# A change to a kernel

A Trainium2 kernel in Tile for eight cores. Each change is traced through the code before it is run; then its result is given, and at the end why.

## The inputs

From the reference program:

~~~python
kernel_name = 'mk_decoder_preln_d1_seqx_r4_e86fe8'
~~~

The reference program's inputs, by name, type and shape, before any split over the cores:

~~~text
x: bfloat16 [16, 256, 512]
fside_S2_0: bfloat16 [256]
ctx_2048: bfloat16 [16, 256, 512]
L0_attn_w_qkv: bfloat16 [1536, 512]
L0_attn_w_proj: bfloat16 [512, 512]
L0_xattn_k: bfloat16 [32, 512]
L0_ffn_gate_w: bfloat16 [512, 1536]
L0_ffn_up_w: bfloat16 [512, 1536]
L0_ffn_down_w: bfloat16 [1536, 512]
L0_ffn_gate_scale: bfloat16 [1536]
L0_ffn_up_scale: bfloat16 [1536]
L0_ffn_down_scale: bfloat16 [512]
~~~

## The kernel

This version passes the check below. Lines that stand in the diff are not repeated here, as marked.

~~~python
import concourse.bass as bass
import concourse.tile as tile
from concourse import mybir
BF = mybir.dt.bfloat16
F32 = mybir.dt.float32
U16 = mybir.dt.uint16
OP = mybir.AluOpType
AF = mybir.ActivationFunctionType
AX = mybir.AxisListType
GROUP = [list(range(8))]
MAGIC = 12582912.0
SCALE = 32.0 ** -0.5
NEG = -9000000000000000.0
EPS = 1e-5
def input_shard_spec():
    cores = ("core_a", "core_b", "hbm")
    return {
        "x": (cores, None, None),
        "ctx_2048": (cores, None, None),
        "L0_ffn_gate_w": (None, cores),
        "L0_ffn_up_w": (None, cores),
        "L0_ffn_down_w": (None, cores),
        "L0_ffn_gate_scale": (cores,),
        "L0_ffn_up_scale": (cores,),
        "L0_ffn_down_scale": (cores,),
    }
def rev(ap):
    (ps, pn), (s, n) = ap.ap
    return bass.AP(tensor=ap.tensor, offset=ap.offset + s * (n - 1), ap=[[ps, pn], [-s, n]])
def kernel(tc, ins, outs):
    nc = tc.nc
    V, S, G, PE, SP = nc.vector, nc.scalar, nc.gpsimd, nc.tensor, nc.sync
    x, ctx, skip = ins["x"], ins["ctx_2048"], ins["fside_S2_0"]
    wqkv, wproj, kf = ins["L0_attn_w_qkv"], ins["L0_attn_w_proj"], ins["L0_xattn_k"]
    gw, uw, dw = ins["L0_ffn_gate_w"], ins["L0_ffn_up_w"], ins["L0_ffn_down_w"]
    out = outs[0]
    from contextlib import ExitStack
    with ExitStack() as es:
        const = es.enter_context(tc.sbuf_pool(name="const", bufs=1))
        work = es.enter_context(tc.sbuf_pool(name="work", bufs=2))
        small = es.enter_context(tc.sbuf_pool(name="small", bufs=4))
        prep_es = ExitStack()
        prep = prep_es.enter_context(tc.sbuf_pool(name="prep", bufs=1))
        psum = es.enter_context(tc.tile_pool(name="psum", bufs=2, space=bass.MemoryType.PSUM))
        dram = es.enter_context(tc.tile_pool(name="dram", bufs=1, space=bass.MemoryType.DRAM))
        def ps(tag, shape, dt=F32):
            t = psum.tile([128, 512], F32, name="ps_" + tag, tag=tag, bufs=1 if tag in "xm" else 2)
            n = 1
            for s in shape[1:]:
                n *= s
            a = t[:]
            if dt == BF:
                a = a.bitcast(BF)
            a = a[:, 0:n]
            if len(shape) == 3:
                a = a.rearrange("p (a b) -> p a b", a=shape[1])
            elif len(shape) == 4:
# ... lines 58 to 209 stand in the diff
        G.memset(va[:, :, :, :, 32:33], 1.0)
        res = const.tile([128, 4, 512], F32, name="res")
        def ln_apply(src, tag):
            st = small.tile([128, 6], F32, name="st")
            mv = small.tile([128, 2], F32, name="mv")
            V.bn_stats(st[:], src)
            V.bn_aggr(mv[:], st[:])
            rs = small.tile([128, 1], F32, name="rs")
            V.tensor_scalar(out=rs[:], in0=mv[:, 1:2], scalar1=EPS, scalar2=None, op0=OP.add)
            G.tensor_tensor(out=rs[:], in0=rs[:], in1=mhalf[:, 0:1], op=OP.pow)
            nb = small.tile([128, 1], F32, name="nb")
            V.tensor_scalar(out=nb[:], in0=mv[:, 0:1], scalar1=-1.0, scalar2=rs[:], op0=OP.mult, op1=OP.mult)
            y = work.tile([128, 512], BF, name="ln_" + tag)
            S.activation(out=y[:], in_=src, func=AF.Identity, bias=nb[:], scale=rs[:])
            return y
        def qkv_steps(t):
            def qk(which, dst, sc, c2, tag):
                p = ps(tag, [128, 2, 256])
                for ci in range(2):
                    o = which * 512 + (c2 + ci) * 128
                    for kc in range(4):
                        PE.matmul(p[:, ci, :], lhsT=wT[:, kc, o:o + 128], rhs=xqT[:, kc, t].rearrange("p b n -> p (b n)"), start=(kc == 0), stop=(kc == 3))
                S.activation(out=dst[:, c2:c2 + 2, t].rearrange("p c b n -> p c (b n)"), in_=p, func=AF.Copy, scale=sc)
            def vv(b, tag):
                p = ps(tag, [128, 16, 32])
                for kc in range(4):
                    PE.matmul(p.rearrange("p h d -> p (h d)"), lhsT=xqT[:, kc, t, b, :], rhs=wT[:, kc, 1024:1536], start=(kc == 0), stop=(kc == 3))
                V.tensor_scalar(out=va[:, t, b, :, 0:32], in0=p, scalar1=swt[:, 0:1], scalar2=None, op0=OP.mult)
            return [lambda: qk(0, qT, sswq[:], 0, "y"), lambda: qk(0, qT, sswq[:], 2, "y"),
                    lambda: qk(1, kT, swt[:, 0:1], 0, "y"), lambda: qk(1, kT, swt[:, 0:1], 2, "y"),
                    lambda: vv(0, "x"), lambda: vv(1, "m")]
        def attn_steps(t, aT):
            nu = t + 1
            nchunk = 4 // nu
            units = [(b, u) for b in range(2) for u in range(nu)]
            st = {}
            def scores(k, g):
                b, u = units[k]
                if g == 0:
                    nm = work.tile([128, 128], BF, name="nm")
                    G.memset(nm[:], 0.0)
                    st[k] = {"nm": nm}
                gs = slice(32 * g, 32 * g + 32)
                sp = ps("s", [128, nchunk, nu, 128])
                PE.matmul(sp[:, :, t, :], lhsT=ident[:], rhs=mask[:, 0:nchunk, :], start=True, stop=False, skip_group_check=True)
                for ci in range(nchunk):
                    PE.matmul(sp[:, ci], lhsT=qT[gs, u * nchunk + ci, t, b, :], rhs=kT[gs, u * nchunk + ci, 0:nu, b, :], start=False, stop=(ci == nchunk - 1), skip_group_check=True)
                V.tensor_reduce(out=st[k]["nm"][:, 32 * g + u * nchunk:32 * g + (u + 1) * nchunk], in_=sp.rearrange("p c k m -> p c (k m)"), axis=AX.X, op=OP.max, negate=True)
            def negmax(k):
                nmp = ps("e", [128, 128], BF)
                PE.transpose(nmp, st[k]["nm"][:], ident[:])
                st[k]["nmT"] = work.tile([128, 128], BF, name="nmT")
                V.tensor_copy(st[k]["nmT"][:], nmp)
                st[k]["pT"] = work.tile([128, 4, nchunk, nu, 128], BF, name="pT")
            def probs(k, g):
                b, u = units[k]
                gs = slice(32 * g, 32 * g + 32)
                pT, nmT = st[k]["pT"], st[k]["nmT"]
                sp = ps("e", [128, nchunk, nu, 128])
                for ci in range(nchunk):
                    c = u * nchunk + ci
                    for mb in range(nu):
                        PE.matmul(sp[:, ci, mb], lhsT=kT[gs, c, mb, b, :], rhs=qT[gs, c, t, b, :], start=True, stop=False, skip_group_check=True)
                        PE.matmul(sp[:, ci, mb], lhsT=sel[gs, c, :], rhs=nmT[gs, :], start=False, stop=True, skip_group_check=True)
                S.activation(out=pT[:, g], in_=sp, func=AF.Exp)
                G.affine_select(out=pT[:, g, :, t, :], in_=pT[:, g, :, t, :], pattern=[[0, nchunk], [1, 128]], compare_op=OP.is_ge, fill=0.0, base=0, channel_multiplier=-1)
            def pvs(k, half):
                b, u = units[k]
                if u == 0 and half == 0:
                    st["av", b] = work.tile([128, 16, 32], F32, name="av")
                h0 = (u * nchunk + half * 2) * 4
                p = ps("e", [128, 8, 33])
                for hi in range(8):
                    c, g = (h0 + hi) // 4, (h0 + hi) % 4
                    for mb in range(nu):
                        PE.matmul(p[:, hi, :], lhsT=st[k]["pT"][:, g, c - u * nchunk, mb, :], rhs=va[:, mb, b, h0 + hi, :], start=(mb == 0), stop=(mb == nu - 1))
                rc = small.tile([128, 8, 1], F32, name="rc")
                V.reciprocal(rc[:], p[:, :, 32:33])
                V.tensor_tensor(out=st["av", b][:, h0:h0 + 8, :], in0=p[:, :, 0:32], in1=rc[:].to_broadcast([128, 8, 32]), op=OP.mult)
            def finish(b):
                avf = st["av", b][:].rearrange("p h d -> p (h d)")
                dq = small.tile([128, 1], F32, name="dq")
                V.tensor_reduce(out=dq[:], in_=avf, axis=AX.X, op=OP.max, apply_absolute_value=True)
                V.tensor_scalar(out=dq[:], in0=dq[:], scalar1=1e-5, scalar2=1.0 / 127.0, op0=OP.max, op1=OP.mult)
                mu = small.tile([128, 1], F32, name="mu")
                V.reciprocal(mu[:], dq[:])
                V.tensor_scalar(out=avf, in0=avf, scalar1=mu[:], scalar2=MAGIC, op0=OP.mult, op1=OP.add)
                aq = work.tile([128, 512], BF, name="aq")
# ... lines 298 to 304 stand in the diff
                steps.append(lambda: f(*a))
            for g in range(4):
                add(scores, 0, g)
            add(negmax, 0)
            for k in range(n):
                for g in range(4):
                    if k + 1 < n:
                        add(scores, k + 1, g)
                    add(probs, k, g)
                if k + 1 < n:
                    add(negmax, k + 1)
                for half in range(nchunk // 2):
                    add(pvs, k, half)
                if units[k][1] == nu - 1:
                    add(finish, units[k][0])
            return steps
        def proj_steps(t, aT, vT, us):
            def pj(hh):
# ... lines 323 to 329 stand in the diff
                v = ln_apply(res[:, q, :], "v")
                pb = ps("m", [128, 4, 128], BF)
                transposes(pb, v[:], permI[:])
# ... lines 333 to 347 stand in the diff
                q = t * 2 + hh
                st = {}
                def kvs(a, hh=hh, q=q, st=st):
                    if a == 0:
                        st["kv"] = late.tile([128, 4, 64, 16], BF, name="kv")
# ... lines 353 to 375 stand in the diff
                    steps.append(lambda a=a, f=kvs: f(a))
# ... lines 377 to 382 stand in the diff
                    steps.append(lambda h=h, f=zsum: f(h))
                steps.append(resid)
            return steps
        def ffn_steps(t):
            st = {}
            def ln3(hh):
                if hh == 0:
                    st["yT"] = late.tile([128, 4, 2, 128], BF, name="yT")
                    st["hT"] = late.tile([128, 12, 256], BF, name="hT")
                    st["fo"] = late.tile([128, 2, 512], BF, name="fo")
                y = ln_apply(res[:, t * 2 + hh, :], "y")
                pb = ps("m", [128, 4, 128], BF)
                transposes(pb, y[:], ident[:])
                S.copy(out=st["yT"][:, :, hh, :], in_=pb)
            def gu(c2, w):
                p = ps("se"[w], [128, 2, 256])
                for ci in range(2):
                    for kc in range(4):
                        PE.matmul(p[:, ci, :], lhsT=gut[:, :, (w * 4 + kc) * 12 + c2 + ci], rhs=st["yT"][:, kc].rearrange("p h n -> p (h n)"), start=(kc == 0), stop=(kc == 3))
                if w == 0:
                    st["sg"] = work.tile([128, 2, 256], F32, name="sg")
                    S.activation(out=st["sg"][:], in_=p, func=AF.Silu)
                else:
                    V.tensor_tensor(out=st["hT"][:, c2:c2 + 2, :], in0=p, in1=st["sg"][:], op=OP.mult)
            def down(hh, part):
                if part == 0:
                    st["d"] = ps("y", [128, 512])
                for c in range(part * 4, part * 4 + 4):
                    PE.matmul(st["d"], lhsT=st["hT"][:, c, hh * 128:(hh + 1) * 128], rhs=dwt[:, c], start=(c == 0), stop=(c == 11))
                if part == 2:
                    V.tensor_tensor(out=st["fo"][:, hh, :], in0=st["d"], in1=res[:, t * 2 + hh, :], op=OP.add)
            def send():
                stage_out(t, st["fo"])
            steps = [lambda: ln3(0), lambda: ln3(1)]
            for c2 in range(0, 12, 2):
                for w in range(2):
                    steps.append(lambda c2=c2, w=w: gu(c2, w))
            for hh in range(2):
                for part in range(3):
                    steps.append(lambda hh=hh, part=part: down(hh, part))
# ... lines 423 to 429 stand in the diff
            ov = out[:, :, :].rearrange("(r b) d l -> b d r l", b=2)
# ... lines 431 to 454 stand in the diff
~~~

## The check

Each version is built for the chip and then run in the instruction-level simulator with its race detector on. The run must end, and the outputs must be finite and agree with the reference within bounds. A version can fail by a data race, a semaphore race, a deadlock, NaN or inf, wrong values, a read of memory that it has not written, or a refusal by the build. The simulator fills memory that was never written with NaN and refuses most reads of bytes that still belong to an earlier tile. Tile gives a tile its slot at its first write; tiles of one tag take their slots in the order in which the code first writes them, while other ready work may be reordered; a deadlock over slots is found when the kernel is built. The race detector takes semaphore waits and drains, with what follows from them, as order. Queue order serves between TensorE's matmuls and transposes, except in the row-tile case below; on another engine it does not order a compute instruction's write after an earlier compute instruction's read, whatever the distance. It also counts as data races, when nothing orders them, two engines on one PSUM bank and 32-partition quadrant, reads included; two matmuls from different row tiles of one tiling mode into one bank and quadrant; and two Pool instructions in which different Q7 cores both read or both write the same 16 partitions, the cores being counted from each operand's start partition. A wait on an engine's compute instruction covers its earlier compute instructions. Most reads of SBUF or PSUM bytes last written under another tensor's name are refused, padding included.

## Change 1, to the kernel above

~~~diff
--- before.py
+++ after.py
@@ -58,152 +58,199 @@
                 a = a.rearrange("p (a b c) -> p a b c", a=shape[1], b=shape[2])
             return a
         xn = prep.tile([128, 2, 2, 512], BF, name="xn")
-        wraw = prep.tile([128, 16, 512], BF, name="wraw")
+        wraw = prep.tile([128, 12, 512], BF, name="wraw")
         wv = wqkv[:, :].rearrange("(o p) c -> p o c", p=128)
+        for b in range(2):
+            SP.dma_start(out=xn[:, 0, b, :], in_=x[b, 0:128, :])
         for q in range(6):
             (S if q % 2 == 0 else SP).dma_start(out=wraw[:, 2 * q:2 * q + 2, :], in_=wv[:, 2 * q:2 * q + 2, :])
         for b in range(2):
-            SP.dma_start(out=xn[:, :, b, :], in_=x[b].rearrange("(t p) c -> p t c", p=128))
-        SP.dma_start(out=wraw[:, 12:16, :], in_=wproj[:, :].rearrange("(o p) c -> p o c", p=128))
-        kr = prep.tile([32, 640], BF, name="kr")
-        kl = prep.tile([32, 512], BF, name="kl")
-        SP.dma_start(out=kl[:], in_=kf[:, :])
-        xp = const.tile([128, 4, 512], BF, name="xp")
-        cp = const.tile([128, 4, 512], BF, name="cp")
-        skp = const.tile([128, 4], BF, name="skp")
-        for b in range(2):
-            SP.dma_start(out=cp[b * 64:(b + 1) * 64], in_=ctx[b].rearrange("(q p) c -> p q c", p=64))
-        fraw = prep.tile([128, 3, 768], BF, name="fraw")
-        SP.dma_start(out=fraw[:, 0, :].rearrange("p (k n) -> p k n", k=4), in_=gw[:, :].rearrange("(k p) n -> p k n", p=128))
-        SP.dma_start(out=fraw[:, 1, :].rearrange("p (k n) -> p k n", k=4), in_=uw[:, :].rearrange("(k p) n -> p k n", p=128))
-        SP.dma_start(out=fraw[:, 2, :], in_=dw[:, :].rearrange("(p k) n -> p (k n)", k=12))
-        fsc = prep.tile([128, 2, 192], BF, name="fsc")
-        SP.dma_start(out=fsc[:, 0, :], in_=ins["L0_ffn_gate_scale"][:].unsqueeze(0).to_broadcast([128, 192]))
-        SP.dma_start(out=fsc[:, 1, :], in_=ins["L0_ffn_up_scale"][:].unsqueeze(0).to_broadcast([128, 192]))
-        dsc = prep.tile([128, 64], BF, name="dsc")
-        SP.dma_start(out=dsc[:], in_=ins["L0_ffn_down_scale"][:].unsqueeze(0).to_broadcast([128, 64]))
-        for b in range(2):
-            SP.dma_start(out=xp[b * 64:(b + 1) * 64], in_=x[b].rearrange("(q p) c -> p q c", p=64))
-        with nc.allow_non_contiguous_dma(reason="small vectors"):
-            for b in range(2):
-                SP.dma_start(out=skp[b * 64:(b + 1) * 64, :], in_=skip[:].rearrange("(q p) -> p q", p=64))
-        kpad = dram.tile([32, 640], BF, name="kpad")
-        V.memset(kr[:, 512:640], 0.0)
-        V.tensor_copy(rev(kr[:, 0:512]), kl[:])
-        SP.dma_start(out=kpad[:], in_=kr[:])
+            SP.dma_start(out=xn[:, 1, b, :], in_=x[b, 128:256, :])
         ones = const.tile([128, 128], BF, name="ones")
         V.memset(ones[:], 1.0)
         ident = const.tile([128, 128], BF, name="ident")
         G.affine_select(out=ident[:], in_=ones[:], pattern=[[-1, 128]], compare_op=OP.is_equal, fill=0.0, base=0, channel_multiplier=1)
-        permI = const.tile([128, 128], BF, name="permI")
-        for b in range(2):
-            V.tensor_copy(permI[:].rearrange("p (j b h) -> p b h j", j=8, h=8, b=2)[:, b], ident[:].rearrange("p (b h j) -> p b h j", b=2, h=8, j=8)[:, b])
-        zer = prep.tile([128, 4, 128], BF, name="zer")
-        V.memset(zer[:], 0.0)
+        mhalf = const.tile([128, 4], F32, name="mhalf")
+        V.memset(mhalf[:], -0.5)
         mask = const.tile([128, 4, 128], BF, name="mask")
-        G.affine_select(out=mask[:], in_=zer[:], pattern=[[0, 4], [-1, 128]], compare_op=OP.is_ge, fill=NEG, base=0, channel_multiplier=1)
+        G.memset(mask[:], 0.0)
+        G.affine_select(out=mask[:], in_=mask[:], pattern=[[0, 4], [-1, 128]], compare_op=OP.is_ge, fill=NEG, base=0, channel_multiplier=1)
         sel = const.tile([128, 4, 128], BF, name="sel")
         for g in range(4):
             G.affine_select(out=sel[32 * g:32 * g + 32], in_=ones[32 * g:32 * g + 32, :].unsqueeze(1).to_broadcast([32, 4, 128]), pattern=[[-1, 4], [0, 128]], compare_op=OP.is_equal, fill=0.0, base=0, channel_multiplier=1)
-        red = prep.tile([128, 2, 8], BF, name="red")
-        with nc.allow_low_precision(reason="0/1 sums"):
-            V.tensor_reduce(out=red[:].rearrange("p b j -> p j b"), in_=ident[:].rearrange("p (i j b) -> p j b i", i=8, j=8), axis=AX.X, op=OP.add)
-        zsel = const.tile([128, 8, 2, 8, 8], BF, name="zsel")
-        G.memset(zsel[:], 0.0)
-        for h in range(8):
-            G.tensor_copy(zsel[:, h, :, h, :], red[:])
-        red2 = prep.tile([128, 16], BF, name="red2")
-        with nc.allow_low_precision(reason="0/1 sums"):
-            V.tensor_reduce(out=red2[:], in_=ident[:].rearrange("p (q j) -> p q j", j=8), axis=AX.X, op=OP.add)
-        skf = const.tile([128, 4], F32, name="skf")
-        V.tensor_copy(skf[:], skp[:])
-        bsk = const.tile([128, 4, 16, 8], BF, name="bsk")
-        for q in range(4):
-            V.tensor_scalar(out=bsk[:, q], in0=red2[:].unsqueeze(2).to_broadcast([128, 16, 8]), scalar1=skf[:, q:q + 1], scalar2=None, op0=OP.mult)
-        mhalf = const.tile([128, 4], F32, name="mhalf")
-        V.memset(mhalf[:], -0.5)
         swt = const.tile([128, 2], F32, name="swt")
         isw = const.tile([128, 2], F32, name="isw")
         sswq = const.tile([128, 1], F32, name="sswq")
         wT = const.tile([128, 4, 2048], BF, name="wT")
-        for wi, (lo, hi, cnt) in enumerate(((0, 12, 1536 * 512.0), (12, 16, 512 * 512.0))):
-            pt = ps("x", [128, 512])
-            for q in range(lo, hi, 4):
-                wabs = prep.tile([128, 4, 512], BF, name="wabs", bufs=2)
-                V.tensor_scalar(out=wabs[:].bitcast(U16), in0=wraw[:, q:q + 4].bitcast(U16), scalar1=0x7FFF, scalar2=None, op0=OP.bitwise_and)
-                for o in range(q, q + 4):
-                    PE.matmul(pt, lhsT=ones[:], rhs=wabs[:, o - q, :], start=(o == lo), stop=(o == hi - 1))
+        def wsum(pt, wabs, src, first, last):
+            n = src.shape[1]
+            V.tensor_scalar(out=wabs.bitcast(U16), in0=src.bitcast(U16), scalar1=0x7FFF, scalar2=None, op0=OP.bitwise_and)
+            for o in range(n):
+                PE.matmul(pt, lhsT=ones[:], rhs=wabs[:, o, :], start=(first and o == 0), stop=(last and o == n - 1))
+        def wscale(pt, wi, cnt):
             tot = small.tile([128, 1], F32, name="tot")
             V.tensor_reduce(out=tot[:], in_=pt, axis=AX.X, op=OP.add)
             V.tensor_scalar(out=swt[:, wi:wi + 1], in0=tot[:], scalar1=1.0 / cnt, scalar2=1e-5, op0=OP.mult, op1=OP.max)
             V.reciprocal(isw[:, wi:wi + 1], swt[:, wi:wi + 1])
             if wi == 0:
                 V.tensor_scalar(out=sswq[:], in0=swt[:, 0:1], scalar1=SCALE, scalar2=None, op0=OP.mult)
-            for q in range(lo, hi, 2):
-                V.tensor_scalar(out=wraw[:, q:q + 2], in0=wraw[:, q:q + 2], scalar1=isw[:, wi:wi + 1], scalar2=192.0, op0=OP.mult, op1=OP.add)
-                V.tensor_scalar(out=wraw[:, q:q + 2], in0=wraw[:, q:q + 2], scalar1=193.0, scalar2=191.0, op0=OP.min, op1=OP.max)
-                for o in range(q, q + 2):
-                    pb = ps("sye"[o % 3], [128, 4, 128], BF)
-                    for kc in range(4):
-                        PE.transpose(pb[:, kc, :], wraw[:, o, kc * 128:(kc + 1) * 128], ident[:])
-                    if o % 2 == 0:
-                        S.activation(out=wT[:, :, o * 128:(o + 1) * 128], in_=pb, func=AF.Copy, bias=-192.0)
-                    else:
-                        V.tensor_scalar(out=wT[:, :, o * 128:(o + 1) * 128], in0=pb, scalar1=-192.0, scalar2=None, op0=OP.add)
-        xqT = const.tile([128, 4, 2, 2, 128], BF, name="xqT")
-        mv1 = const.tile([128, 4, 2], F32, name="mv1")
-        am1 = const.tile([128, 4], F32, name="am1")
-        xc = prep.tile([128, 4, 512], F32, name="xc")
-        for q in range(4):
-            st = small.tile([128, 6], F32, name="st")
-            V.bn_stats(st[:], xn[:, q // 2, q % 2, :])
-            V.bn_aggr(mv1[:, q, :], st[:])
-            V.tensor_scalar(out=xc[:, q], in0=xn[:, q // 2, q % 2, :], scalar1=mv1[:, q, 0:1], scalar2=None, op0=OP.subtract)
-            V.tensor_reduce(out=am1[:, q:q + 1], in_=xc[:, q], axis=AX.X, op=OP.max, apply_absolute_value=True)
-        rs1 = const.tile([128, 4], F32, name="rs1")
-        V.tensor_scalar(out=rs1[:], in0=mv1[:, :, 1], scalar1=EPS, scalar2=None, op0=OP.add)
-        G.tensor_tensor(out=rs1[:], in0=rs1[:], in1=mhalf[:], op=OP.pow)
-        dq1 = const.tile([128, 4], F32, name="dq1")
-        V.tensor_mul(dq1[:], am1[:], rs1[:])
-        V.tensor_scalar(out=dq1[:], in0=dq1[:], scalar1=1e-5, scalar2=1.0 / 127.0, op0=OP.max, op1=OP.mult)
-        mu1 = const.tile([128, 4], F32, name="mu1")
-        V.reciprocal(mu1[:], dq1[:])
-        V.tensor_mul(mu1[:], mu1[:], rs1[:])
+        def ternary(src, wi, o0, tags, onv):
+            n = src.shape[1]
+            V.tensor_scalar(out=src, in0=src, scalar1=isw[:, wi:wi + 1], scalar2=192.0, op0=OP.mult, op1=OP.add)
+            V.tensor_scalar(out=src, in0=src, scalar1=193.0, scalar2=191.0, op0=OP.min, op1=OP.max)
+            for o in range(n):
+                pb = ps(tags[(o0 + o) % len(tags)], [128, 4, 128], BF)
+                for kc in range(4):
+                    PE.transpose(pb[:, kc, :], src[:, o, kc * 128:(kc + 1) * 128], ident[:])
+                dst = wT[:, :, (o0 + o) * 128:(o0 + o + 1) * 128]
+                if onv(o0 + o):
+                    V.tensor_scalar(out=dst, in0=pb, scalar1=-192.0, scalar2=None, op0=OP.add)
+                else:
+                    S.activation(out=dst, in_=pb, func=AF.Copy, bias=-192.0)
         def transposes(dst, src, idn):
             for a in range(4):
                 PE.transpose(dst[:, a, :], src[:, a * 128:(a + 1) * 128], idn)
-        for q in range(4):
-            V.tensor_scalar(out=xc[:, q], in0=xc[:, q], scalar1=mu1[:, q:q + 1], scalar2=MAGIC, op0=OP.mult, op1=OP.add)
-            xq = work.tile([128, 512], BF, name="xq")
-            V.tensor_scalar(out=xq[:], in0=xc[:, q], scalar1=MAGIC, scalar2=dq1[:, q:q + 1], op0=OP.subtract, op1=OP.mult)
-            pb = ps("m", [128, 4, 128], BF)
-            transposes(pb, xq[:], ident[:])
-            S.copy(out=xqT[:, :, q // 2, q % 2, :], in_=pb)
-        fg = prep.tile([128, 3, 768], BF, name="fg")
-        frg = prep.tile([128, 16, 2, 4, 12], BF, name="frg")
-        frd = prep.tile([128, 768], BF, name="frd")
-        V.tensor_scalar(out=fg[:].bitcast(U16), in0=fraw[:].bitcast(U16), scalar1=0x7F80, scalar2=None, op0=OP.bitwise_and)
-        V.tensor_scalar(out=fg[:], in0=fg[:], scalar1=2.0 ** -6, scalar2=24.0, op0=OP.max, op1=OP.mult)
-        V.tensor_add(fraw[:], fraw[:], fg[:])
-        V.tensor_sub(fraw[:], fraw[:], fg[:])
-        for w in range(2):
-            V.tensor_tensor(out=frg[:, :, w].rearrange("p m k c -> p k m c"), in0=fraw[:, w, :].rearrange("p (k m c) -> p k m c", k=4, c=12), in1=fsc[:, w, :].rearrange("p (m c) -> p m c", c=12).unsqueeze(1).to_broadcast([128, 4, 16, 12]), op=OP.mult)
-        V.tensor_tensor(out=frd[:].rearrange("p (c n) -> p c n", c=12), in0=fraw[:, 2, :].rearrange("p (c n) -> p c n", c=12), in1=dsc[:].unsqueeze(1).to_broadcast([128, 12, 64]), op=OP.mult)
+        xqT = const.tile([128, 4, 2, 2, 128], BF, name="xqT")
+        mv1 = const.tile([128, 4, 2], F32, name="mv1")
+        ng1 = const.tile([128, 4], F32, name="ng1")
+        am1 = const.tile([128, 4], F32, name="am1")
+        rs1 = const.tile([128, 4], F32, name="rs1")
+        dq1 = const.tile([128, 4], F32, name="dq1")
+        mu1 = const.tile([128, 4], F32, name="mu1")
+        xc = prep.tile([128, 4, 512], F32, name="xc")
+        def ln1_stats(t):
+            for q in (2 * t, 2 * t + 1):
+                st = small.tile([128, 6], F32, name="st")
+                V.bn_stats(st[:], xn[:, t, q % 2, :])
+                V.bn_aggr(mv1[:, q, :], st[:])
+                V.tensor_scalar(out=ng1[:, q:q + 1], in0=mv1[:, q, 0:1], scalar1=-1.0, scalar2=None, op0=OP.mult)
+                S.activation(out=xc[:, q], in_=xn[:, t, q % 2, :], func=AF.Identity, bias=ng1[:, q:q + 1])
+            c = slice(2 * t, 2 * t + 2)
+            V.tensor_scalar(out=rs1[:, c], in0=mv1[:, c, 1], scalar1=EPS, scalar2=None, op0=OP.add)
+            G.tensor_tensor(out=rs1[:, c], in0=rs1[:, c], in1=mhalf[:, c], op=OP.pow)
+        def ln1_quant(t):
+            c = slice(2 * t, 2 * t + 2)
+            V.tensor_reduce(out=am1[:, c], in_=xc[:, c], axis=AX.X, op=OP.max, apply_absolute_value=True)
+            V.tensor_mul(dq1[:, c], am1[:, c], rs1[:, c])
+            V.tensor_scalar(out=dq1[:, c], in0=dq1[:, c], scalar1=1e-5, scalar2=1.0 / 127.0, op0=OP.max, op1=OP.mult)
+            V.reciprocal(mu1[:, c], dq1[:, c])
+            V.tensor_mul(mu1[:, c], mu1[:, c], rs1[:, c])
+            for q in (2 * t, 2 * t + 1):
+                S.activation(out=xc[:, q], in_=xc[:, q], func=AF.Copy, scale=mu1[:, q:q + 1], bias=MAGIC)
+                xq = work.tile([128, 512], BF, name="xq")
+                V.tensor_scalar(out=xq[:], in0=xc[:, q], scalar1=MAGIC, scalar2=dq1[:, q:q + 1], op0=OP.subtract, op1=OP.mult)
+                pb = ps("m", [128, 4, 128], BF)
+                transposes(pb, xq[:], ident[:])
+                S.copy(out=xqT[:, :, t, q % 2, :], in_=pb)
+        pt0 = ps("x", [128, 512])
+        ln1_stats(0)
+        for q in range(0, 12, 2):
+            wabs = prep.tile([128, 2, 512], BF, name="wabs", bufs=3)
+            wsum(pt0, wabs[:], wraw[:, q:q + 2], q == 0, q == 10)
+            if q == 4:
+                ln1_quant(0)
+        wscale(pt0, 0, 1536 * 512.0)
+        for q in range(0, 12, 4):
+            ternary(wraw[:, q:q + 4], 0, q, "sye", lambda o: o % 2 == 1)
+        ln1_stats(1)
+        ln1_quant(1)
+        xp = const.tile([128, 4, 512], BF, name="xp")
+        cp = const.tile([128, 4, 512], BF, name="cp")
+        skp = const.tile([128, 4], BF, name="skp")
+        kr = prep.tile([32, 640], BF, name="kr")
+        kl = prep.tile([32, 512], BF, name="kl")
+        SP.dma_start(out=kl[:], in_=kf[:, :])
+        for b in range(2):
+            SP.dma_start(out=cp[b:128:2], in_=ctx[b].rearrange("(q p) c -> p q c", p=64))
+        kpad = dram.tile([32, 640], BF, name="kpad")
+        G.memset(kr[:, 512:640], 0.0)
+        V.tensor_copy(rev(kr[:, 0:512]), kl[:])
+        SP.dma_start(out=kpad[:], in_=kr[:])
+        prep_es.close()
+        late = es.enter_context(tc.sbuf_pool(name="late", bufs=2, reuse_waits="tile"))
+        permI = const.tile([128, 128], BF, name="permI")
+        zsel = const.tile([128, 2, 2, 16], BF, name="zsel")
+        bsk = const.tile([128, 4, 8, 8, 2], BF, name="bsk")
+        x2T = const.tile([128, 4, 4, 128], BF, name="x2T")
+        def const_steps():
+            def perm():
+                G.tensor_copy(permI[:].rearrange("p (j b h) -> p h j b", j=8, h=8, b=2), ident[:].rearrange("p (h j b) -> p h j b", b=2, h=8, j=8))
+            def zs():
+                red = small.tile([128, 16], BF, name="red", bufs=1)
+                with nc.allow_low_precision(reason="0/1 sums"):
+                    V.tensor_reduce(out=red[:], in_=ident[:].rearrange("p (i jb) -> p jb i", i=8), axis=AX.X, op=OP.add)
+                G.memset(zsel[:], 0.0)
+                for h2 in range(2):
+                    G.tensor_copy(zsel[:, h2, h2, :], red[:])
+            def bs():
+                red2 = small.tile([128, 8, 2], BF, name="red2", bufs=1)
+                skf = small.tile([128, 4], F32, name="skf", bufs=1)
+                with nc.allow_low_precision(reason="0/1 sums"):
+                    V.tensor_reduce(out=red2[:], in_=ident[:].rearrange("p (h j b) -> p h b j", h=8, b=2), axis=AX.X, op=OP.add)
+                V.tensor_copy(skf[:], skp[:])
+                for q in range(4):
+                    G.tensor_scalar(out=bsk[:, q], in0=red2[:].unsqueeze(2).to_broadcast([128, 8, 8, 2]), scalar1=skf[:, q:q + 1], scalar2=None, op0=OP.mult)
+            def ct(q):
+                pb = ps("m", [128, 4, 128], BF)
+                transposes(pb, cp[:, q, :], permI[:])
+                S.copy(out=x2T[:, q], in_=pb)
+            def loads():
+                for b in range(2):
+                    SP.dma_start(out=xp[b:128:2], in_=x[b].rearrange("(q p) c -> p q c", p=64))
+                with nc.allow_non_contiguous_dma(reason="small vectors"):
+                    for b in range(2):
+                        SP.dma_start(out=skp[b:128:2, :], in_=skip[:].rearrange("(q p) -> p q", p=64))
+            return [loads, perm, zs, bs] + [lambda q=q: ct(q) for q in range(4)]
+        def wproj_steps():
+            st = {}
+            def load():
+                st["w"] = late.tile([128, 4, 64, 16], BF, name="kv")[:].rearrange("p a n h -> p (a n h)").rearrange("p (z o c) -> p z o c", z=2, o=4)
+                SP.dma_start(out=st["w"][:, 0], in_=wproj[:, :].rearrange("(o p) c -> p o c", p=128))
+            def sums():
+                pt = ps("x", [128, 512])
+                wsum(pt, st["w"][:, 1], st["w"][:, 0], True, True)
+                wscale(pt, 1, 512 * 512.0)
+            def tern(o):
+                ternary(st["w"][:, 0, o:o + 2], 1, 12 + o, "xm", lambda o: False)
+            return [load, sums, lambda: tern(0), lambda: tern(2)]
         fwg = const.tile([128, 8, 1536], BF, name="fwg")
         fwd = const.tile([128, 8, 768], BF, name="fwd")
-        with tc.collective(replica_groups=GROUP, shared_outs=[fwg[:], fwd[:]], sems=1) as cc:
-            inc = cc.remote_dma_broadcast_einops(fwg[:], frg[:].rearrange("p m w k c -> p (m w k c)"), remote_sem=cc.sems[0], repeat="R p f -> S p R f")
-            inc += cc.remote_dma_broadcast_einops(fwd[:], frd[:], remote_sem=cc.sems[0], repeat="R p f -> S p R f")
-            cc.wait_inc(cc.sems[0], inc, acquire=[fwg[:], fwd[:]])
+        def fw_steps():
+            st = {}
+            def load():
+                fraw = late.tile([128, 12, 256], BF, name="hT")[:].rearrange("p a b -> p (a b)")[:, 0:2304].rearrange("p (w n) -> p w n", w=3)
+                fs = late.tile([128, 4, 2, 128], BF, name="yT")[:].rearrange("p a b c -> p (a b c)")
+                st.update(fraw=fraw, fsc=fs[:, 0:384].rearrange("p (w n) -> p w n", w=2), dsc=fs[:, 384:448])
+                SP.dma_start(out=fraw[:, 0, :].rearrange("p (k n) -> p k n", k=4), in_=gw[:, :].rearrange("(k p) n -> p k n", p=128))
+                SP.dma_start(out=fraw[:, 1, :].rearrange("p (k n) -> p k n", k=4), in_=uw[:, :].rearrange("(k p) n -> p k n", p=128))
+                SP.dma_start(out=fraw[:, 2, :], in_=dw[:, :].rearrange("(p k) n -> p (k n)", k=12))
+                SP.dma_start(out=st["fsc"][:, 0, :], in_=ins["L0_ffn_gate_scale"][:].unsqueeze(0).to_broadcast([128, 192]))
+                SP.dma_start(out=st["fsc"][:, 1, :], in_=ins["L0_ffn_up_scale"][:].unsqueeze(0).to_broadcast([128, 192]))
+                SP.dma_start(out=st["dsc"], in_=ins["L0_ffn_down_scale"][:].unsqueeze(0).to_broadcast([128, 64]))
+            def rnd():
+                fraw = st["fraw"]
+                fg = late.tile([128, 12, 256], BF, name="hT")[:].rearrange("p a b -> p (a b)")[:, 0:2304].rearrange("p (w n) -> p w n", w=3)
+                V.tensor_scalar(out=fg.bitcast(U16), in0=fraw.bitcast(U16), scalar1=0x7F80, scalar2=None, op0=OP.bitwise_and)
+                V.tensor_scalar(out=fg, in0=fg, scalar1=2.0 ** -6, scalar2=24.0, op0=OP.max, op1=OP.mult)
+                V.tensor_add(fraw, fraw, fg)
+                V.tensor_sub(fraw, fraw, fg)
+            def scale():
+                fraw, fsc, dsc = st["fraw"], st["fsc"], st["dsc"]
+                fr = late.tile([128, 4, 64, 16], BF, name="kv")[:].rearrange("p a n h -> p (a n h)")
+                frg = fr[:, 0:1536].rearrange("p (m w k c) -> p m w k c", w=2, k=4, c=12)
+                frd = fr[:, 1536:2304]
+                for w in range(2):
+                    V.tensor_tensor(out=frg[:, :, w].rearrange("p m k c -> p k m c"), in0=fraw[:, w, :].rearrange("p (k m c) -> p k m c", k=4, c=12), in1=fsc[:, w, :].rearrange("p (m c) -> p m c", c=12).unsqueeze(1).to_broadcast([128, 4, 16, 12]), op=OP.mult)
+                V.tensor_tensor(out=frd.rearrange("p (c n) -> p c n", c=12), in0=fraw[:, 2, :].rearrange("p (c n) -> p c n", c=12), in1=dsc.unsqueeze(1).to_broadcast([128, 12, 64]), op=OP.mult)
+                st.update(frg=fr[:, 0:1536], frd=frd)
+            def gather():
+                with tc.collective(replica_groups=GROUP, shared_outs=[fwg[:], fwd[:]], sems=1) as cc:
+                    inc = cc.remote_dma_broadcast_einops(fwg[:], st["frg"], remote_sem=cc.sems[0], repeat="R p f -> S p R f")
+                    inc += cc.remote_dma_broadcast_einops(fwd[:], st["frd"], remote_sem=cc.sems[0], repeat="R p f -> S p R f")
+                    cc.wait_inc(cc.sems[0], inc, acquire=[fwg[:], fwd[:]])
+            return [load, rnd, scale, gather]
         gut = fwg[:].rearrange("p r (m q) -> p (r m) q", m=16)
         dwt = fwd[:].rearrange("p r (c n) -> p c r n", c=12)
-        x2T = const.tile([128, 4, 4, 128], BF, name="x2T")
-        for q in range(4):
-            pb = ps("m", [128, 4, 128], BF)
-            transposes(pb, cp[:, q, :], permI[:])
-            S.copy(out=x2T[:, q], in_=pb)
-        prep_es.close()
-        late = es.enter_context(tc.sbuf_pool(name="late", bufs=2, reuse_waits="tile"))
         qT = const.tile([128, 4, 2, 2, 128], BF, name="qT")
         kT = const.tile([128, 4, 2, 2, 128], BF, name="kT")
         va = const.tile([128, 2, 2, 16, 33], BF, name="va")
@@ -298,7 +345,7 @@
                 V.tensor_scalar(out=aq[:], in0=avf, scalar1=MAGIC, scalar2=dq[:], op0=OP.subtract, op1=OP.mult)
                 pb = ps("m", [128, 4, 128], BF)
                 transposes(pb, aq[:], ident[:])
-                S.copy(out=aT[:, :, :, b, :], in_=pb.rearrange("p k (h n) -> p k h n", h=2))
+                S.copy(out=aT[:, :, :, :, b], in_=pb.rearrange("p k (h n) -> p k h n", h=2))
             steps = []
             n = len(units)
             def add(f, *a):
@@ -323,7 +370,7 @@
                 q = t * 2 + hh
                 p = ps("y", [128, 512])
                 for kc in range(4):
-                    PE.matmul(p, lhsT=aT[:, kc, hh].rearrange("p b n -> p (b n)"), rhs=wT[:, kc, 1536:2048], start=(kc == 0), stop=(kc == 3))
+                    PE.matmul(p, lhsT=aT[:, kc, hh].rearrange("p n b -> p (n b)"), rhs=wT[:, kc, 1536:2048], start=(kc == 0), stop=(kc == 3))
                 V.scalar_tensor_tensor(out=res[:, q, :], in0=p, scalar=swt[:, 1:2], in1=xp[:, q, :], op0=OP.mult, op1=OP.add)
             def ln(hh):
                 q = t * 2 + hh
@@ -333,15 +380,15 @@
                 S.copy(out=vT[:, hh], in_=pb)
                 G.tensor_tensor(out=us[:, hh, :], in0=v[:], in1=cp[:, q, :], op=OP.mult)
             return [lambda: pj(0), lambda: pj(1), lambda: ln(0), lambda: ln(1)]
-        def load_conv(t, hh):
-            h0 = t * 16 + hh * 8
-            TX = late.tile([128, 2, 8, 512], BF, name="TX", tag="TX")
+        def load_conv(q, half):
+            h0 = q * 8 + half * 4
+            TX = late.tile([128, 2, 4, 512], BF, name="TX", tag="TX", bufs=4)
             ka = kpad[:, :]
-            SP.dma_start(out=TX[:, 0], in_=bass.AP(tensor=ka.tensor, offset=ka.offset + h0 * 640, ap=[[1, 128], [640, 8], [1, 512]]))
+            SP.dma_start(out=TX[:, 0], in_=bass.AP(tensor=ka.tensor, offset=ka.offset + h0 * 640, ap=[[1, 128], [640, 4], [1, 512]]))
             for b in range(2):
                 for j in range(8):
-                    SP.dma_start(out=TX[j * 2 + b:128:16, 1], in_=ctx[b, h0 * 8:h0 * 8 + 64, :].rearrange("(h i) l -> i h l", i=8))
-            return TX
+                    SP.dma_start(out=TX[j * 2 + b:128:16, 1], in_=ctx[b, h0 * 8:h0 * 8 + 32, :].rearrange("(h i) l -> i h l", i=8))
+            loaded[q, half] = TX
         def conv_steps(t, vT, us):
             steps = []
             for hh in range(2):
@@ -353,23 +400,24 @@
                     V.tensor_tensor(out=st["kv"][:, a].rearrange("p (i j) h -> p i j h", i=8), in0=vT[:, hh, a].rearrange("p (i h) -> p i h", i=8).unsqueeze(2).to_broadcast([128, 8, 8, 16]), in1=x2T[:, q, a].rearrange("p (j h) -> p j h", j=8).unsqueeze(1).to_broadcast([128, 8, 8, 16]), op=OP.mult)
                 def head(hh=hh, q=q, st=st):
                     gp = ps("m", [128, 512])
-                    PE.matmul(gp, lhsT=bsk[:, q].rearrange("p q j -> p (q j)"), rhs=us[:, hh, :], start=True, stop=True)
+                    PE.matmul(gp, lhsT=bsk[:, q].rearrange("p h j b -> p (h j b)"), rhs=us[:, hh, :], start=True, stop=True)
                     w2 = work.tile([128, 512], BF, name="w2", bufs=1)
                     V.tensor_tensor(out=w2[:], in0=gp, in1=cp[:, q, :], op=OP.mult)
                     st["xo"] = ps("x", [128, 512])
                     PE.matmul(st["xo"], lhsT=ident[:], rhs=w2[:], start=True, stop=False)
                 def conv(h, st=st, q=q):
-                    TX, kv = loaded[q], st["kv"]
+                    TX, kv = loaded[q, h // 4], st["kv"]
                     y = ps("y", [128, 512])
                     for a in range(4):
-                        PE.matmul(y[:, 0:512 - a * 128], lhsT=kv[:, a].rearrange("p n (b h) -> p (n b) h", b=2)[:, :, h], rhs=TX[:, 0, h, a * 128:512], start=(a == 0), stop=(a == 3))
+                        PE.matmul(y[:, 0:512 - a * 128], lhsT=kv[:, a].rearrange("p n (b h) -> p (n b) h", b=2)[:, :, h], rhs=TX[:, 0, h % 4, a * 128:512], start=(a == 0), stop=(a == 3))
                     yb = work.tile([128, 512], BF, name="yb", bufs=3)
                     S.copy(out=yb[:], in_=rev(y))
-                    z = work.tile([128, 512], BF, name="z", bufs=3)
-                    V.tensor_tensor(out=z[:], in0=yb[:], in1=TX[:, 1, h, :], op=OP.mult)
+                    z = work.tile([128, 512], BF, name="z", bufs=6)
+                    V.tensor_tensor(out=z[:], in0=yb[:], in1=TX[:, 1, h % 4, :], op=OP.mult)
                     st[h] = z
                 def zsum(h, st=st):
-                    PE.matmul(st["xo"], lhsT=zsel[:, h].rearrange("p b h j -> p (b h j)"), rhs=st[h][:], start=False, stop=(h == 7))
+                    g = slice(h // 2 * 32, h // 2 * 32 + 32)
+                    PE.matmul(st["xo"][g, :], lhsT=zsel[:, h % 2].rearrange("p h j -> p (h j)"), rhs=st[h][:], start=False, stop=(h % 2 == 1), skip_group_check=True)
                 def resid(q=q, st=st):
                     V.tensor_tensor(out=res[:, q, :], in0=res[:, q, :], in1=st["xo"], op=OP.add)
                 for a in range(4):
@@ -377,6 +425,9 @@
                 steps.append(head)
                 for h in range(8):
                     steps.append(lambda h=h, f=conv: f(h))
+                    if h % 4 == 3 and q * 2 + h // 4 + 4 < 8:
+                        n = q * 2 + h // 4 + 4
+                        steps.append(lambda n=n: load_conv(n // 2, n % 2))
                     if h >= 2:
                         steps.append(lambda h=h, f=zsum: f(h - 2))
                 for h in (6, 7):
@@ -423,7 +474,7 @@
             steps.append(send)
             return steps
         def stage_out(t, fo):
-            ev = late.tile([128, 8, 1024], BF, name="ev", tag="TX")
+            ev = late.tile([128, 8, 1024], BF, name="ev", tag="ev", bufs=1)
             with tc.collective(replica_groups=GROUP, shared_outs=[ev[:]], sems=1) as cc:
                 inc = cc.remote_dma_broadcast_einops(ev[:], fo[:].rearrange("p h n -> p (h n)"), remote_sem=cc.sems[0], repeat="R p f -> S p R f")
                 cc.wait_inc(cc.sems[0], inc, acquire=[ev[:]])
@@ -431,24 +482,21 @@
             for b in range(2):
                 for hh in range(2):
                     eng = SP if hh == 0 else S
-                    eng.dma_start(out=ov[b, t * 128 + hh * 64:t * 128 + hh * 64 + 64], in_=ev[b * 64:(b + 1) * 64, :, hh * 512:(hh + 1) * 512])
+                    eng.dma_start(out=ov[b, t * 128 + hh * 64:t * 128 + hh * 64 + 64], in_=ev[b:128:2, :, hh * 512:(hh + 1) * 512])
         def run(*streams):
-            todo = [((i + 0.5) / len(s), k, f) for k, s in enumerate(streams) for i, f in enumerate(s)]
+            todo = [(a + (b - a) * (i + 0.5) / len(s), k, f) for k, (s, a, b) in enumerate(streams) for i, f in enumerate(s)]
             for _, _, f in sorted(todo, key=lambda e: e[:2]):
                 f()
-        aTs = [const.tile([128, 4, 2, 2, 64], BF, name="aT%d" % t) for t in range(2)]
+        aTs = [const.tile([128, 4, 2, 64, 2], BF, name="aT%d" % t) for t in range(2)]
         vTs = [const.tile([128, 2, 4, 128], BF, name="vT%d" % t) for t in range(2)]
         uss = [const.tile([128, 2, 512], BF, name="us%d" % t) for t in range(2)]
         loaded = {}
-        for q in range(2):
-            loaded[q] = load_conv(q // 2, q % 2)
-        def loader(q):
-            loaded[q] = load_conv(q // 2, q % 2)
-        run(qkv_steps(0))
-        run(attn_steps(0, aTs[0]) + proj_steps(0, aTs[0], vTs[0], uss[0]), qkv_steps(1))
-        a1 = attn_steps(1, aTs[1]) + proj_steps(1, aTs[1], vTs[1], uss[1])
-        run(a1, conv_steps(0, vTs[0], uss[0]))
-        loader(2)
-        loader(3)
-        run(conv_steps(1, vTs[1], uss[1]), ffn_steps(0))
-        run(ffn_steps(1))
+        def first_loads():
+            for n in range(4):
+                load_conv(n // 2, n % 2)
+        attn = [attn_steps(t, aTs[t]) for t in range(2)]
+        proj = [proj_steps(t, aTs[t], vTs[t], uss[t]) for t in range(2)]
+        run((qkv_steps(0), 0, 1))
+        run((attn[0], 0, 1), (qkv_steps(1), 0.1, 0.9), (wproj_steps(), 0.2, 0.8), (const_steps(), 0.4, 1), (fw_steps(), 0.3, 1), ([first_loads], 0.6, 0.8))
+        run((proj[0] + conv_steps(0, vTs[0], uss[0]), 0, 1), (attn[1] + proj[1], 0, 1))
+        run((conv_steps(1, vTs[1], uss[1]), 0, 0.4), (ffn_steps(0), 0, 0.6), (ffn_steps(1), 0.45, 1))
~~~

### Trace

1. The hunks, in the diff's order.
 - Prologue: `wraw` shrinks to 12 rows and `wabs` to [128,2,512] with bufs=3. LN1 is split by `t`, with a new `ng1`. `fraw`, `fg`, `frg`, `frd`, `zer`, `red` and `red2` leave `prep`.
 - `late` opens earlier. `const_steps`, `wproj_steps` and `fw_steps` borrow the `late` tags `kv`, `hT` and `yT`.
 - `zsel` becomes [128,2,2,16] and `bsk` [128,4,8,8,2]. `permI`, `xp`, `cp` and `skp` use row order (n b).
 - `aT` becomes [128,4,2,64,2], and the projection's lhsT follows.
 - `load_conv(q, half)`: TX is [128,2,4,512] with bufs=4.
 - `conv_steps`: `z` bufs=6, `zsum` writes 32 partitions, loads sit among the steps.
 - `stage_out`: `ev` leaves tag `TX` for its own tag, bufs=1; the output DMA steps partitions by 2.
 - `run` takes intervals; the streams are rearranged.

2. Row order. Does every party agree on partition = n*2+b? `cp[b:128:2]`, `xp[b:128:2]` and `skp[b:128:2, :]` put row n of batch b at 2n+b. `aT[:, :, :, :, b]` with lhsT `"p n b -> p (n b)"` gives the same order in `res`. `permI` maps (h j b) to column (j b h), as transposed before. `ev[b:128:2, ...]` reads the same order out. They agree.

3. `zsum`. `red[p, jb]` is 1 where p%16 == jb, and conv's output partition is i*16+j*2+b. For h=0 the lhsT has columns 0..15 set, into partitions 0..31; for h=5, `h % 2` = 1, columns 16..31, group 64..95, so partition 80+jb = h*16+jb; for h=7 it is 112+jb. That is (h j b).
 The head's `start=True` writes all 512 columns on all four quadrants, so the bits are set and each `zsum` adds, as the Trainium skill's PSUM page states. Every operand spans 128 rows, so only column tiles differ and queue order serves. How the group check treats the head's group, with a `stop` per quadrant under `skip_group_check=True`, is not printed.

4. TX loads. `first_loads` makes (0,0), (0,1), (1,0), (1,1), four slots. After q=0, h=3: n = 4, `load_conv(2, 0)`, which needs the first slot, whose readers conv h=0..3 are already written. After q=1, h=7: n = 7, (3,1). For q=2, n = 8 is refused by `< 8`. The last h0 is 28, so rows 28..31 of `kpad`; the last element per row is 127+511 = 638 < 640. No slot cycle arises.

5. PSUM tags with one buffer. `pt0` holds "x" through the abs loop, while `ln1_quant(0)` takes "m". In the second `run`, "x" and "m" are taken and read out within each step. `xo` holds "x" from head to resid in the third and fourth `run`, where the other streams take only s, e, y and m. `d` holds one "y" slot of two at about 0.41 to 0.56, after conv's end at 0.4. No deadlock.

6. Borrowed tiles. `w[:, 0]` is loaded before `sums`, and `w[:, 1]` is written by `wsum` before the matmuls read it. `fraw` 0:2304 is filled by three loads of 768 columns; `fs` 0:448 by three scale loads; `fr` 0:2304 by the products. Each read is under the name that wrote it. `skp` is loaded in `loads`, two steps before `bs`. The new Pool instructions touch only SBUF.

7. LN1. `ng1` is minus the mean, added by ACT as a bias; `AF.Copy` with a pointer scale and bias `MAGIC` rounds as the vector instruction did, up to ties. The ternary weights still pass through 192 in bf16. Values hold.

8. Space. `ev` used to sit in TX's two 16384-byte slots; now TX is 4 x 8192 = 32768 bytes and `ev` adds 16384 of its own. Does it still fit? Each tag reserves bufs times its largest tile, padded to 32 bytes per partition.
 - const: `wT` 16384; `fwg` 24576; `fwd` 12288; `res` 8192; `va` 4224; `xp`, `cp`, `xqT`, `x2T`, `qT`, `kT` 6 x 4096 = 24576; `aT`, `vT`, `us` 6 x 2048 = 12288; `mask`, `sel`, `bsk` 3072; `ones`, `ident`, `permI` 768; `zsel` 128; eleven small ones 352. Sum 106848.
 - work: `xq`, `ln_v`, `ln_y`, `aq` 8192; `nm`, `nmT` 1024; `pT` 8192; `av` 4096; `sg` 4096; `w2` 1024; `yb` 3072; `z` 6144. Sum 35840.
 - small: eight tags x 4 x 32 = 1024, and `red`, `red2`, `skf` 96. Sum 1120.
 - late: TX 32768; `ev` 16384; `kv` 16384; `hT` 12288; `yT` 4096; `fo` 4096. Sum 86016.
 Total 229824 bytes.

9. Against the limit: the Trainium skill's SBUF page gives 224 KiB active per partition and about 208 KiB usable after the DMA-descriptor scratch, that is 212992 bytes. The total is 16832 over that, and 448 over even the full 229376.
 The same sum for the passing version: `zsel` is 2048 rather than 128, `z` 3072, and late 69632. The const smalls differ by nothing that matters (`skf` in for `ng1`), and small lacks the 96. That gives 108768 + 32768 + 1024 + 69632 = 212192, which is 800 under 212992. So the passing code fits the limit, and the sum does not contradict it.

10. Can anything be shared to save it? `prep` (about 33 KB) is closed by `prep_es.close()` before `late` opens, and `late` is already counted in its place. `const`, `work` and `small` stay open to the end of `es`. `xqT` or `cp` dying early does not help, since no other tile carries their tags. Without any padding the total would still be near 228950, above 212992.

11. Remaining place: the second `ev` reuses the one slot while peers write into it. The wait lies inside the collective, whose ready signals come from the builder and are not printed. It comes later than allocation anyway.

12. Weighing: indices, layouts, PSUM tags and load order all close. The sum of the pools exceeds the usable partition by about 16.4 KiB, through `ev`'s own tag and `z` at six buffers, and this is met at build time on every schedule. The forecast is a refusal by the build for lack of SBUF; the doubt left is whether the allocator's limit is really 208 KiB and its padding as counted.

Verdict before the run: the build refuses it (chance of passing: 20 in 100).

### Result

The version was refused by the build.

~~~text
ValueError: Not enough space for pool "late" with 84 kb per partition, max_allocated=0 in MemoryType.SB. There was 67.40625 kb per partition left
Pool allocated at kernel.py:200
~~~

## Trying a fix

Steps 8 and 9 found it: "late" with 84 kb is their 86016 bytes, and 67.40625 kb left is 69024, so 16992 must go. Two 8192-byte halves of `ev` in TX's four slots save 16384; `z` at five buffers saves 1024, enough together.

~~~diff
--- before.py
+++ after.py
@@ -413,5 +413,5 @@
                     yb = work.tile([128, 512], BF, name="yb", bufs=3)
                     S.copy(out=yb[:], in_=rev(y))
-                    z = work.tile([128, 512], BF, name="z", bufs=6)
+                    z = work.tile([128, 512], BF, name="z", bufs=5)
                     V.tensor_tensor(out=z[:], in0=yb[:], in1=TX[:, 1, h % 4, :], op=OP.mult)
                     st[h] = z
@@ -475,13 +475,14 @@
             return steps
         def stage_out(t, fo):
-            ev = late.tile([128, 8, 1024], BF, name="ev", tag="ev", bufs=1)
-            with tc.collective(replica_groups=GROUP, shared_outs=[ev[:]], sems=1) as cc:
-                inc = cc.remote_dma_broadcast_einops(ev[:], fo[:].rearrange("p h n -> p (h n)"), remote_sem=cc.sems[0], repeat="R p f -> S p R f")
-                cc.wait_inc(cc.sems[0], inc, acquire=[ev[:]])
+            ev = [late.tile([128, 8, 512], BF, name="ev%d" % hh, tag="TX", bufs=4) for hh in range(2)]
+            with tc.collective(replica_groups=GROUP, shared_outs=[ev[0][:], ev[1][:]], sems=1) as cc:
+                inc = cc.remote_dma_broadcast_einops(ev[0][:], fo[:, 0, :], remote_sem=cc.sems[0], repeat="R p f -> S p R f")
+                inc += cc.remote_dma_broadcast_einops(ev[1][:], fo[:, 1, :], remote_sem=cc.sems[0], repeat="R p f -> S p R f")
+                cc.wait_inc(cc.sems[0], inc, acquire=[ev[0][:], ev[1][:]])
             ov = out[:, :, :].rearrange("(r b) d l -> b d r l", b=2)
             for b in range(2):
                 for hh in range(2):
                     eng = SP if hh == 0 else S
-                    eng.dma_start(out=ov[b, t * 128 + hh * 64:t * 128 + hh * 64 + 64], in_=ev[b:128:2, :, hh * 512:(hh + 1) * 512])
+                    eng.dma_start(out=ov[b, t * 128 + hh * 64:t * 128 + hh * 64 + 64], in_=ev[hh][b:128:2, :, :])
         def run(*streams):
             todo = [(a + (b - a) * (i + 0.5) / len(s), k, f) for k, (s, a, b) in enumerate(streams) for i, f in enumerate(s)]
~~~

`late` falls to 69632 bytes and the room left rises to 70048, a margin of 416. The four halves of both sends follow the eight TX loads, whose readers are written by 0.4 of the last run, so no slot cycle arises. At most three `z` tiles await their `zsum`. Two broadcasts under one semaphore copy the form of `gather`. The doubt is a later fault hidden by the refusal, such as the group check in `zsum` or the borrowed tiles. Chance of passing: 72 in 100.

The patched version stopped with an error in the simulator.

~~~text
concourse.bass_interp.WorkerFailure: Worker process crashed during simulation: 1 (exit code 1), 3 (exit code 1), 4 (exit code 1), 5 (exit code 1), 6 (exit code 1), 7 (exit code 1), 8 (exit code 1)
Worker 1 raised RuntimeError: Attempt to read from psum tensor ps_x_986 but that data is in the middle of an accumulation group.
(The other workers' errors are in this exception's `raised`, and on stderr.)
~~~

### A second try, on top of the first

The first cause and patch held: the space refusal is gone, and a fault that it hid shows. The message, which names worker 1 only in full, says that a read of `ps_x_986` met an open accumulation group. That is likely `xo`. `head` opens its group over 128 partitions with `start=True, stop=False` and no skip. Change 1 made every `zsum` a matmul on 32 partitions with `skip_group_check=True`, so no later `stop` was recorded as closing that group, and `resid` reads it as open. The other printed "x" groups, `pt0`, `pt` and `vv`, end in a plain `stop=True`. The repair tried here is to close the head's group without leaning on the skipped matmuls. `stop=True` in `head` does so and keeps the quadrant sums.

~~~diff
--- before.py
+++ after.py
@@ -405,5 +405,5 @@
                     V.tensor_tensor(out=w2[:], in0=gp, in1=cp[:, q, :], op=OP.mult)
                     st["xo"] = ps("x", [128, 512])
-                    PE.matmul(st["xo"], lhsT=ident[:], rhs=w2[:], start=True, stop=False)
+                    PE.matmul(st["xo"], lhsT=ident[:], rhs=w2[:], start=True, stop=True)
                 def conv(h, st=st, q=q):
                     TX, kv = loaded[q, h // 4], st["kv"]
~~~

The head now opens and closes its own group. It leaves the written-bits set on all four quadrants, and the Trainium skill's PSUM page says that `last_mm` leaves them set, so each `zsum` with `start=False` still adds. The skip keeps those adds out of the check, and `resid` finds no open group. No space total or tile count changes. The doubt is whether the skipped sums are tracked otherwise, and a later fault in values or races, since no output has yet been compared. Chance of passing: 77 in 100.

The patched version passed the check.

The passing run confirms that both refusals are gone; it was not a run on a chip. The halved `ev` in TX's slots and `z` at five buffers cure the space fault and give up one buffer of `z`. The pass after an edit to `head` alone shows that the open group was that of `xo`. `stop=True` in `head` only quiets the simulator's group check, since `last_mm` has no observable effect on hardware. No run tested either hunk of the first patch alone.

## Why change 1 failed

The builder reserves, for each tag, `bufs` times its largest tile, and the open pools must fit one partition together; before the change `ev` cost nothing beyond TX's slots. The second rule is shown by the simulator: a read is refused while a group counts as open, and a `stop` under `skip_group_check=True` did not close it. Before the change the last `zsum`, unskipped and over all 128 partitions, closed the head's group.

On a chip. The build refuses this version, so no program exists and nothing reaches a chip.

The trace in hindsight. The forecast was right, for the true cause. Steps 8 and 9 decided it. With the trace's sums the message's budget is 212832 bytes, which bears out the limit and padding of step 12 to within 160 bytes.

Step 1 is false in naming `const_steps` among the borrowers of `late` tags: it allocates only from `small`, writes `const` tiles and uses PSUM, and only `wproj_steps` and `fw_steps` borrow. The sums do not change.

Step 6 is false in "two steps before `bs`": the list `[loads, perm, zs, bs]` puts `loads` three steps before, and the order still holds.

Step 3 left the group check open, and the second run showed a fault there, hidden by the refusal. Its account of the bits stands: in the patched version the skipped adds give right values. Step 11 left open the peers' writes into a reused `ev` slot; in the patched version there are four halves for four TX slots, and the run reported no race, but the printed lines do not show which slot each half takes.

To carry over. When a tile that shared another tag's slots gets its own tag, or a tag gets more buffers, add up every open pool in bytes and test the same sum on the passing kernel. When matmuls come to skip the group check and the group they add to was opened by one without the skip, see that it is closed without them before it is read.
